# A change to a kernel

A Trainium2 kernel in Tile for eight cores. Each change is traced through the code before it is run; then its result is given, and at the end why.

## The inputs

From the reference program:

~~~python
kernel_name = 'mk_seq_postln_d2_jaxref_r8_17c5dd'
~~~

The reference program's inputs, by name, type and shape, before any split over the cores:

~~~text
L0_attn_x: bfloat16 [4, 512, 128]
L0_attn_Wq: bfloat16 [128, 128]
L0_attn_bq: bfloat16 [128]
L0_attn_Wk: bfloat16 [128, 32]
L0_attn_bk: bfloat16 [32]
L0_attn_Wv: bfloat16 [128, 32]
L0_attn_bv: bfloat16 [32]
L0_attn_ln_g: bfloat16 [128]
L0_attn_ln_b: bfloat16 [128]
L0_attn_Wo: bfloat16 [128, 128]
L0_attn_bo: bfloat16 [128]
L0_ffn_gate_w: bfloat16 [8, 128]
L0_ffn_w1: bfloat16 [8, 128, 704]
L0_ffn_w2: bfloat16 [8, 704, 128]
L0_ffn_w3: bfloat16 [8, 128, 704]
L1_attn_Wq: bfloat16 [128, 64]
L1_attn_Wk: bfloat16 [128, 64]
L1_attn_Wv: bfloat16 [128, 128]
L1_ffn_W1: bfloat16 [128, 512]
L1_ffn_b1: bfloat16 [512]
L1_ffn_quantum_phases: bfloat16 [512]
L1_ffn_quantum_weights_real: bfloat16 [512]
L1_ffn_quantum_weights_imag: bfloat16 [512]
L1_ffn_W2: bfloat16 [512, 128]
L1_ffn_b2: bfloat16 [128]
~~~

## The kernel

This version passes the check below. Lines that stand in the diff are not repeated here, as marked.

~~~python
import math
from concourse import bass, mybir
from concourse.libnrt import ArmIdentity, get_dma_mask_from_physical
ACT = mybir.ActivationFunctionType
ALU = mybir.AluOpType
AX = mybir.AxisListType.X
BF = mybir.dt.bfloat16
FH = mybir.dt.float16
F32 = mybir.dt.float32
I32 = mybir.dt.int32
# ... lines 11 to 16 stand in the diff
    return {"L0_attn_x": (("core_a", "core_b"), None, None)}
def _physical():
    table = {}
    for k in range(128):
        a = ArmIdentity(k, n=128)
        table[a.logical] = a.pa
    return table
def _mask(src, dst):
    return get_dma_mask_from_physical(src.phys, dst.phys)
def kernel(tc, ins, outs):
    nc = tc.nc
    out = outs[0]
    ins = {k: a[tuple(slice(None) for _ in a.shape)] for k, a in ins.items()}
    pas = _physical()
    x = ins["L0_attn_x"][0]
    v, g, s, pe = nc.vector, nc.gpsimd, nc.scalar, nc.tensor
    with (
        tc.tile_pool(name="const", bufs=1) as cp,
        tc.tile_pool(name="work", bufs=1) as wp,
        tc.tile_pool(name="rot", bufs=3) as rp,
        tc.tile_pool(name="psS", bufs=2, space=PSUM) as psS,
        tc.tile_pool(name="psO", bufs=2, space=PSUM) as psO,
        tc.tile_pool(name="psM", bufs=2, space=PSUM) as psM,
    ):
        def big(dt=F32):
            n = 1024 if dt == F32 else 2048
            return psS.tile([128, n], dt, tag="S", name="S")
        def mid(dt=F32):
            n = 512 if dt == F32 else 1024
            return psM.tile([128, n], dt, tag="M", name="M")
        xt = cp.tile([128, 4, 128], BF, name="xt")
        nc.sync.dma_start(out=xt[:], in_=x.rearrange("(p j) d -> p j d", j=4))
        wq = cp.tile([128, 128], BF, name="wq")
# ... lines 50 to 64 stand in the diff
        nc.sync.dma_start(out=lng[:], in_=ins["L0_attn_ln_g"].unsqueeze(1))
        lnb = cp.tile([128, 1], BF, name="lnb")
# ... lines 67 to 93 stand in the diff
                nc.sync.dma_start(out=w2m[r0:r0 + 64, 2 * i + half, :], in_=w2rows[k * 128 + r0:k * 128 + r0 + 64, :])
        wq1 = cp.tile([128, 64], BF, name="wq1")
        nc.sync.dma_start(out=wq1[:], in_=ins["L1_attn_Wq"][:, :])
        wk1 = cp.tile([128, 64], BF, name="wk1")
        nc.sync.dma_start(out=wk1[:], in_=ins["L1_attn_Wk"][:, :])
        wv1 = cp.tile([128, 128], BF, name="wv1")
# ... lines 100 to 201 stand in the diff
            pe.matmul(fp[:, 128:256], lhsT=lnbB[:], rhs=wo[:], start=True, stop=False)
# ... lines 203 to 212 stand in the diff
            sp = big()
            spv = sp[:].rearrange("p (g c) -> p g c", g=2)
            for gi in range(2):
                gg = 2 * gp + gi
                pe.matmul(
                    spv[:, gi, 0:4 * w].rearrange("p (h q) -> p h q", h=4),
                    lhsT=kT[32 * gg:32 * gg + 32, kb * 128:(kb + 1) * 128],
# ... lines 220 to 251 stand in the diff
        def transpose_to(dst, src):
            tp = mid(FH)
            pe.transpose(tp[:, 0:128], src, idh[:])
            v.tensor_copy(dst, tp[:, 0:128])
        def post_attn(t):
            rc = rp.tile([128, 16], F32, tag="rc", name="rc")
            v.reciprocal(rc[:], ovw[t][:, :, 8])
            o = rp.tile([128, 128], FH, tag="o", name="o")
            v.tensor_tensor(
# ... lines 261 to 276 stand in the diff
            v.memset(lg[:, 4:8], -3.0e38)
            v.tensor_copy(lg[:, 0:4], lp[:, 0:4])
            m8 = rp.tile([128, 8], F32, tag="m8", name="m8")
            v.max(m8[:], lg[:])
# ... lines 281 to 286 stand in the diff
            v.tensor_tensor(d[:, 2:3], d[:, 2:3], d[:, 3:4], ALU.subtract)
            c2 = rp.tile([128, 4], F32, tag="c2", name="c2")
            v.tensor_scalar(c2[:], lg[:, 0:4], m8[:, 1:2], d[:, 3:4], ALU.is_ge, ALU.mult)
            v.tensor_scalar(cw[:, t, :], lg[:, 0:4], m8[:, 0:1], d[:, 2:3], ALU.is_ge, ALU.mult)
            v.tensor_tensor(cw[:, t, :], cw[:, t, :], c2[:], ALU.add)
# ... lines 292 to 313 stand in the diff
                for e in range(e0, e1 + 1):
                    rhs = w2[:, k, :] if e0 == e1 else w2m[:, e, :]
                    pe.matmul(
# ... lines 317 to 372 stand in the diff
            s1, s2 = cc.sems
            for arm in tc.SwitchCoreId([ENG.Pool], n=128):
                peer = pas[arm.logical ^ 1]
                mk = _mask(arm.pa, peer)
                cc.remote_dma(x2R[:], x2T[:], remote_sem=s1, pid=peer.pnc, routing_id=peer.rid, dma_engine_mask=mk)
                cc.wait_inc(s1, mk.bit_count(), acquire=[x2R[:]])
            blocks = [(x2T, 0), (x2R, 0), (x2T, 1), (x2R, 1)]
            q1p = mid()
            pe.matmul(q1p[0:64, 0:256], lhsT=wq1[:], rhs=x2T[:].rearrange("d t q -> d (t q)"), start=True, stop=True)
            q1 = wp.tile([64, 256], FH, name="q1")
            v.tensor_copy(q1[:], q1p[0:64, 0:256])
# ... lines 384 to 389 stand in the diff
                s.activation(k1[:, o, :, :], kp1[0:64, 0:256].rearrange("d (t q) -> d t q", t=2), ACT.Copy)
                vp1 = mid()
                for t in range(2):
                    pe.matmul(vp1[:, t * 128:(t + 1) * 128], lhsT=src[:, t, :], rhs=wv1[:], start=True, stop=True)
                v.tensor_copy(v1[:, o::2, 0:128], vp1[:, 0:256].rearrange("p (t d) -> p t d", t=2))
            p1 = wp.tile([128, 2, 2, 256], BF, name="p1")
            for t in range(2):
                sp = big()
                w = 256 - 128 * t
                for o in range(2):
                    pe.matmul(sp[:, o * 512:o * 512 + w], lhsT=k1[:, o, t, :], rhs=q1[:, t * 128:256], start=True, stop=True)
                s.activation(
                    p1[:, t, :, 0:w], sp[:].rearrange("p (o c) -> p o c", o=2)[:, :, 0:w], ACT.Exp, scale=0.125)
                v.tensor_tensor(p1[:, t, 0, 0:128], p1[:, t, 0, 0:128], tri[:, 0:128], ALU.mult)
                v.tensor_tensor(p1[:, t, 1, 0:128], p1[:, t, 1, 0:128], omask[:], ALU.mult)
            x3 = wp.tile([128, 2, 128], FH, name="x3")
            x3T = wp.tile([128, 2, 128], FH, name="x3T")
            for t in range(2):
                o1 = psO.tile([128, 512], F32, tag="O", name="O")
                n = 0
                for kt in range(t + 1):
                    for o in range(2):
                        pe.matmul(
                            o1[:, 0:129], lhsT=p1[:, kt, o, (t - kt) * 128:(t - kt) * 128 + 128], rhs=v1[:, 2 * kt + o, 0:129],
                            start=n == 0, stop=n == 2 * t + 1,
                        )
                        n += 1
                rc = rp.tile([128, 1], F32, tag="rc1", name="rc1")
# ... lines 418 to 425 stand in the diff
            cyc = cp.tile([128, 2, 4], F32, name="cyc")
            ncy = cp.tile([128, 2, 4], I32, name="ncy")
            sc = cp.tile([128, 2, 4], F32, name="sc")
            I2P = 1.0 / (2 * math.pi)
            TWO_PI = 2 * math.pi * (1 - 1e-6)
            v.tensor_scalar(cyc[:, 0, :], th, I2P, None, ALU.mult)
            v.tensor_scalar(cyc[:, 1, :], th, I2P, 0.25, ALU.mult, ALU.add)
            v.tensor_copy(ncy[:], cyc[:])
            v.tensor_tensor(cyc[:], cyc[:], ncy[:], ALU.subtract)
            s.activation(sc[:], cyc[:], ACT.Sin, scale=TWO_PI)
            amp = cp.tile([128, 4], F32, name="amp")
            v.tensor_tensor(amp[:], sc[:, 1, :], wre, ALU.mult)
            am2 = cp.tile([128, 4], F32, name="am2")
            v.tensor_tensor(am2[:], sc[:, 0, :], wim, ALU.mult)
            v.tensor_tensor(amp[:], amp[:], am2[:], ALU.add)
            v.scalar_tensor_tensor(amp[:], amp[:], 0.1, wim, ALU.mult, ALU.mult)
            thc = cp.tile([128, 4], F32, name="thc")
            v.scalar_tensor_tensor(thc[:], b1f, 0.1 * I2P, cyc[:, 0, :], ALU.mult, ALU.add)
            thr = cp.tile([128, 4], F32, name="thr")
            v.tensor_scalar(thr[:], thc[:], TWO_PI, None, ALU.mult)
            act = wp.tile([128, 4, 2, 128], FH, name="act")
            for t in range(2):
                hp = mid()
                for k in range(4):
                    pe.matmul(hp[:, k * 128:(k + 1) * 128], lhsT=fw1[:, k * 128:(k + 1) * 128], rhs=x3T[:, t, :], start=True, stop=True)
                n = rp.tile([128, 4, 128], I32, tag="ni", name="ni")
                w = rp.tile([128, 4, 128], F32, tag="wr", name="wr")
                sn = rp.tile([128, 4, 128], BF, tag="sn", name="sn")
                u = rp.tile([128, 4, 128], FH, tag="u", name="u")
                hv = hp[:, 0:512].rearrange("p (k q) -> p k q", k=4)
                for k in range(4):
                    v.tensor_scalar(n[:, k, :], hv[:, k, :], 0.1 * I2P, thc[:, k:k + 1], ALU.mult, ALU.add)
                v.scalar_tensor_tensor(w[:], hv, 0.1 * I2P, n[:], ALU.mult, ALU.subtract)
                for k in range(4):
                    s.activation(sn[:, k, :], w[:, k, :], ACT.Sin, scale=TWO_PI, bias=thr[:, k:k + 1])
                for k in range(4):
                    v.scalar_tensor_tensor(u[:, k, :], sn[:, k, :], amp[:, k:k + 1], hv[:, k, :], ALU.mult, ALU.add)
                    v.tensor_scalar(act[:, k, t, :], u[:, k, :], b1f[:, k:k + 1], 0.0, ALU.add, ALU.max)
                yp = psO.tile([128, 512], F32, tag="O", name="O")
                pe.matmul(yp[:, 0:128], lhsT=ones[0:1, 0:128], rhs=fb2[:], start=True, stop=False)
                for k in range(4):
# ... lines 467 to 473 stand in the diff
                if r:
                    for t in range(2):
                        cc.remote_dma(
                            fin[:, r // 2, t, r % 2, :], fin[:, 0, t, 0, :], remote_sem=s2,
                            pid=root.pnc, routing_id=root.rid, dma_engine_mask=_mask(arm.pa, root),
                        )
                else:
                    total = sum(2 * _mask(pas[arm.logical + q], root).bit_count() for q in range(1, 8))
                    cc.wait_inc(s2, total, acquire=[fin[:]])
        with tc.If(nc.sync.partition_id() == 0):
            for b in range(4):
                nc.sync.dma_start(
                    out=out[b].rearrange("(t p c) d -> p t (c d)", t=2, c=2),
                    in_=fin[:, b].rearrange("p t c d -> p t (c d)"),
                )
~~~

## The check

Each version is built for the chip and then run in the instruction-level simulator with its race detector on. The run must end, and the outputs must be finite and agree with the reference within bounds. A version can fail by a data race, a semaphore race, a deadlock, NaN or inf, wrong values, a read of memory that it has not written, or a refusal by the build. The simulator fills memory that was never written with NaN and refuses most reads of bytes that still belong to an earlier tile. Tile gives a tile its slot at its first write; tiles of one tag take their slots in the order in which the code first writes them, while other ready work may be reordered; a deadlock over slots is found when the kernel is built. The race detector takes semaphore waits and drains, with what follows from them, as order. Queue order serves between TensorE's matmuls and transposes, except in the row-tile case below; on another engine it does not order a compute instruction's write after an earlier compute instruction's read, whatever the distance. It also counts as data races, when nothing orders them, two engines on one PSUM bank and 32-partition quadrant, reads included; two matmuls from different row tiles of one tiling mode into one bank and quadrant; and two Pool instructions in which different Q7 cores both read or both write the same 16 partitions, the cores being counted from each operand's start partition. A wait on an engine's compute instruction covers its earlier compute instructions. Most reads of SBUF or PSUM bytes last written under another tensor's name are refused, padding included.

## Change 1, to the kernel above

~~~diff
--- before.py
+++ after.py
@@ -11,6 +11,7 @@
 PSUM = bass.MemoryType.PSUM
 ENG = mybir.EngineType
 EPS = 1e-5
+TLIM = 75.0
 NCHUNK = 22
 HID = 704
 def input_shard_spec():
@@ -50,15 +51,20 @@
         s.dma_start(out=wq[:], in_=ins["L0_attn_Wq"][:, :])
         wk4 = cp.tile([128, 4, 32], BF, name="wk4")
         s.dma_start(out=wk4[:], in_=ins["L0_attn_Wk"].unsqueeze(1).to_broadcast([128, 4, 32]))
+        bqr = cp.tile([1, 128], BF, name="bqr")
+        s.dma_start(out=bqr[:], in_=ins["L0_attn_bq"].unsqueeze(0))
+        bkr = cp.tile([1, 4, 32], BF, name="bkr")
+        s.dma_start(out=bkr[:], in_=ins["L0_attn_bk"].unsqueeze(0).unsqueeze(0).to_broadcast([1, 4, 32]))
         wv = cp.tile([128, 32], BF, name="wv")
         s.dma_start(out=wv[:], in_=ins["L0_attn_Wv"][:, :])
-        bqb = cp.tile([128, 1], BF, name="bqb")
-        nc.sync.dma_start(out=bqb[:], in_=ins["L0_attn_bq"].unsqueeze(1))
-        bkb = cp.tile([128, 1], BF, name="bkb")
-        for r in range(4):
-            nc.sync.dma_start(out=bkb[32 * r:32 * r + 32, :], in_=ins["L0_attn_bk"].unsqueeze(1))
-        bvb = cp.tile([128, 32], BF, name="bvb")
-        s.dma_start(out=bvb[:], in_=ins["L0_attn_bv"].unsqueeze(0).to_broadcast([128, 32]))
+        bvr = cp.tile([1, 32], BF, name="bvr")
+        s.dma_start(out=bvr[:], in_=ins["L0_attn_bv"].unsqueeze(0))
+        cs = nc.sync.partition_id() % 2
+        xo = cp.tile([128, 2, 128], BF, name="xo")
+        nc.sync.dma_start(
+            out=xo[:],
+            in_=x.rearrange("(t p two) d -> two p t d", t=2, two=2)[bass.ds(cs, 1)].rearrange("o p t d -> (o p) t d"),
+        )
         wo = cp.tile([128, 128], BF, name="wo")
         nc.sync.dma_start(out=wo[:], in_=ins["L0_attn_Wo"][:, :])
         lng = cp.tile([128, 1], BF, name="lng")
@@ -67,27 +73,17 @@
         nc.sync.dma_start(out=lnb[:], in_=ins["L0_attn_ln_b"].unsqueeze(1))
         bo = cp.tile([1, 128], BF, name="bo")
         nc.sync.dma_start(out=bo[:], in_=ins["L0_attn_bo"].unsqueeze(0))
-        cs = nc.sync.partition_id() % 2
-        xo = cp.tile([128, 2, 128], BF, name="xo")
-        nc.sync.dma_start(
-            out=xo[:],
-            in_=x.rearrange("(t p two) d -> two p t d", t=2, two=2)[bass.ds(cs, 1)].rearrange("o p t d -> (o p) t d"),
-        )
         gwT = cp.tile([128, 4], BF, name="gwT")
         nc.sync.dma_start(out=gwT[:], in_=ins["L0_ffn_gate_w"][0:4, :].rearrange("e d -> d e"))
         w1 = cp.tile([128, 4, HID], BF, name="w1")
         w3 = cp.tile([128, 4, HID], BF, name="w3")
-        for e in range(4):
-            nc.sync.dma_start(out=w1[:, e, :], in_=ins["L0_ffn_w1"][e])
-            nc.sync.dma_start(out=w3[:, e, :], in_=ins["L0_ffn_w3"][e])
+        for e in (0, 2):
+            nc.sync.dma_start(out=w1[:, e:e + 2, :], in_=ins["L0_ffn_w1"][e:e + 2].rearrange("e d h -> d e h"))
+            nc.sync.dma_start(out=w3[:, e:e + 2, :], in_=ins["L0_ffn_w3"][e:e + 2].rearrange("e d h -> d e h"))
         w2 = cp.tile([128, NCHUNK, 128], BF, name="w2")
-        nc.sync.dma_start(
-            out=w2[:],
-            in_=ins["L0_ffn_w2"][0:4].rearrange("e h d -> (e h) d").rearrange("(k p) d -> p k d", p=128),
-        )
+        w2rows = ins["L0_ffn_w2"][0:4].rearrange("e h d -> (e h) d")
+        nc.sync.dma_start(out=w2[:], in_=w2rows.rearrange("(k p) d -> p k d", p=128))
         w2m = cp.tile([128, 4, 128], BF, name="w2m")
-        g.memset(w2m[:], 0.0)
-        w2rows = ins["L0_ffn_w2"][0:4].rearrange("e h d -> (e h) d")
         for i, k in enumerate((5, 16)):
             for half in range(2):
                 r0 = 64 * half
@@ -100,102 +96,101 @@
         nc.sync.dma_start(out=wv1[:], in_=ins["L1_attn_Wv"][:, :])
         fw1 = cp.tile([128, 512], BF, name="fw1")
         nc.sync.dma_start(out=fw1[:], in_=ins["L1_ffn_W1"][:, :])
+        fr = cp.tile([4, 4, 128], BF, name="fr")
+        for i, nm in enumerate(("b1", "quantum_phases", "quantum_weights_real", "quantum_weights_imag")):
+            nc.sync.dma_start(out=fr[:, i, :], in_=ins["L1_ffn_" + nm].rearrange("(k p) -> k p", p=128))
         fw2 = cp.tile([128, 4, 128], BF, name="fw2")
         nc.sync.dma_start(out=fw2[:], in_=ins["L1_ffn_W2"].rearrange("(k p) d -> p k d", p=128))
-        fb = cp.tile([128, 4, 4], BF, name="fb")
-        for i, nm in enumerate(("b1", "quantum_phases", "quantum_weights_real", "quantum_weights_imag")):
-            nc.sync.dma_start(out=fb[:, i, :], in_=ins["L1_ffn_" + nm].rearrange("(k p) -> p k", p=128))
         fb2 = cp.tile([1, 128], BF, name="fb2")
         nc.sync.dma_start(out=fb2[:], in_=ins["L1_ffn_b2"].unsqueeze(0))
-        ones = cp.tile([128, 132], BF, name="ones")
+        ones = cp.tile([128, 258], BF, name="ones")
         g.memset(ones[:], 1.0)
+        blk = cp.tile([128, 16], BF, name="blk")
+        g.affine_select(blk[:], ones[:, 0:16], pattern=[[-8, 16]], compare_op=ALU.is_ge, fill=0.0, base=0, channel_multiplier=1)
+        g.affine_select(blk[:], blk[:], pattern=[[8, 16]], compare_op=ALU.is_ge, fill=0.0, base=7, channel_multiplier=-1)
         idb = cp.tile([128, 128], BF, name="idb")
         g.affine_select(idb[:], ones[:, 0:128], pattern=[[1, 128]], compare_op=ALU.is_equal, fill=0.0, base=0, channel_multiplier=-1)
+        tri = cp.tile([128, 132], BF, name="tri")
+        g.affine_select(tri[:], ones[:, 0:132], pattern=[[1, 132]], compare_op=ALU.is_ge, fill=0.0, base=0, channel_multiplier=-1)
         idh = cp.tile([128, 128], FH, name="idh")
         g.tensor_copy(idh[:], idb[:])
-        tri = cp.tile([128, 132], BF, name="tri")
-        g.affine_select(tri[:], ones[:], pattern=[[1, 132]], compare_op=ALU.is_ge, fill=0.0, base=0, channel_multiplier=-1)
-        tri1 = cp.tile([128, 132], BF, name="tri1")
-        g.affine_select(tri1[:], ones[:], pattern=[[1, 132]], compare_op=ALU.is_ge, fill=0.0, base=-1, channel_multiplier=-1)
-        hm = cp.tile([128, 4], F32, name="hm")
-        hmt = cp.tile([128, 4, 32], F32, name="hmt")
-        g.memset(hmt[:], 0.0)
-        for h in range(4):
-            g.memset(hmt[:, h, 8 * h:8 * h + 8], 1.0)
-        hb = cp.tile([128, 4, 4, 32], BF, name="hb")
-        for r in range(4):
-            g.tensor_copy(hb[:, :, r, :], hmt[:])
+        va = wp.tile([128, 4, 4, 9], FH, name="va")
+        g.memset(va[:], 1.0)
         nhalf = cp.tile([128, 2], F32, name="nhalf")
         g.memset(nhalf[:], -0.5)
         ebase = cp.tile([128, 2], F32, name="ebase")
         g.memset(ebase[:], math.e)
-        pcid = pe.partition_id() % 2
-        vcid = v.partition_id() % 2
-        junk = cp.tile([128, 4, 128], BF, name="junk")
-        v.tensor_tensor(junk[:], hb[:].rearrange("p h r c -> p h (r c)"), idb[:].unsqueeze(1).to_broadcast([128, 4, 128]), ALU.mult)
-        v.tensor_reduce(hm[:], junk[:], axis=AX, op=ALU.add)
-        qs = cp.tile([128, 4], F32, name="qs")
-        v.tensor_scalar(qs[:], hm[:], 1.0 / math.sqrt(8.0), None, ALU.mult)
-        qb = cp.tile([128, 4], F32, name="qb")
-        bqf = cp.tile([128, 1], F32, name="bqf")
-        v.tensor_copy(bqf[:], bqb[:])
-        v.tensor_scalar(qb[:], qs[:], bqf[:], None, ALU.mult)
-        bkf = cp.tile([128, 1], F32, name="bkf")
-        v.tensor_copy(bkf[:], bkb[:])
-        cmask = cp.tile([128, 64], BF, name="cmask")
-        v.tensor_copy(
-            cmask[:],
-            tri[:, 0:130].rearrange("p (i two) -> p i two", two=2)[:, 0:64, bass.ds(vcid, 1)].rearrange("p i o -> p (i o)"),
-        )
-        omask = cp.tile([128, 128], BF, name="omask")
-        v.tensor_copy(omask[:], tri1[:, bass.ds(vcid, 128)])
-        xT = wp.tile([128, 512], BF, name="xT")
-        xTp = mid(BF)
-        for j in range(4):
-            pe.transpose(xTp[:, j * 128:(j + 1) * 128], xt[:, j, :], idb[:])
-        xTv = xT[:].rearrange("d (p j) -> d j p", j=4)
-        v.tensor_copy(xTv[:, 0:2, :], xTp[:, 0:256].rearrange("d (j p) -> d j p", j=2))
-        s.activation(xTv[:, 2:4, :], xTp[:, 256:512].rearrange("d (j p) -> d j p", j=2), ACT.Copy)
-        qp = mid()
-        pe.matmul(
-            qp[:, 0:256], lhsT=wq[:],
-            rhs=xT[:].rearrange("d (i two) -> d i two", two=2)[:, :, bass.ds(pcid, 1)].rearrange("d i o -> d (i o)"),
-            start=True, stop=True,
-        )
-        kp = big()
-        pe.matmul(kp[:, 0:512], lhsT=wk4[:].rearrange("d r c -> d (r c)"), rhs=xT[:], start=True, stop=True)
-        vp = big()
-        for kb in range(4):
-            pe.matmul(vp[:, kb * 32:(kb + 1) * 32], lhsT=xT[:, kb * 128:(kb + 1) * 128], rhs=wv[:], start=True, stop=True)
-        qz = wp.tile([128, 4, 256], FH, name="qz")
-        kT = wp.tile([128, 512], FH, name="kT")
-        v.tensor_scalar(kT[:, 0:256], kp[:, 0:256], bkf[:], None, ALU.add)
-        for h in range(4):
-            if h % 2:
-                v.tensor_scalar(qz[:, h, :], qp[:, 0:256], qs[:, h:h + 1], qb[:, h:h + 1], ALU.mult, ALU.add)
-            else:
-                s.activation(qz[:, h, :], qp[:, 0:256], ACT.Identity, scale=qs[:, h:h + 1], bias=qb[:, h:h + 1])
-        v.tensor_scalar(kT[:, 256:512], kp[:, 256:512], bkf[:], None, ALU.add)
-        va = wp.tile([128, 4, 4, 9], FH, name="va")
-        v.memset(va[:], 1.0)
-        v.tensor_tensor(
-            va[:, :, :, 0:8],
-            vp[:, 0:128].rearrange("p (k h d) -> p k h d", k=4, h=4),
-            bvb[:].rearrange("p (h d) -> p h d", h=4).unsqueeze(1).to_broadcast([128, 4, 4, 8]),
-            ALU.add,
-        )
-        wg = cp.tile([128, 128], F32, name="wg")
+        tri1 = cp.tile([128, 132], BF, name="tri1")
+        g.affine_select(tri1[:], ones[:, 0:132], pattern=[[1, 132]], compare_op=ALU.is_ge, fill=0.0, base=-1, channel_multiplier=-1)
+        for i in range(2):
+            g.memset(w2m[64:128, 2 * i, :], 0.0)
+            g.memset(w2m[0:64, 2 * i + 1, :], 0.0)
+        avg = cp.tile([128, 128], FH, name="avg")
+        g.memset(avg[:], 1.0 / 128)
         lngf = cp.tile([128, 1], F32, name="lngf")
         g.tensor_copy(lngf[:], lng[:])
+        wg = cp.tile([128, 128], F32, name="wg")
         g.tensor_scalar(wg[:], wo[:], lngf[:], None, ALU.mult)
         wgh = cp.tile([128, 128], FH, name="wgh")
         g.tensor_copy(wgh[:], wg[:])
         lnbB = cp.tile([128, 128], BF, name="lnbB")
         g.tensor_copy(lnbB[:], lnb[:].to_broadcast([128, 128]))
-        avg = cp.tile([128, 128], FH, name="avg")
-        g.memset(avg[:], 1.0 / 128)
         wc = cp.tile([128, 128], FH, name="wc")
         xr = cp.tile([128, 2, 128], F32, name="xr")
+        pcid = pe.partition_id() % 2
+        vcid = v.partition_id() % 2
+        hm = cp.tile([128, 4], F32, name="hm")
+        hmq = cp.tile([128, 4], F32, name="hmq")
+        cmask = cp.tile([128, 64], BF, name="cmask")
+        omask = cp.tile([128, 128], BF, name="omask")
+        bqk = cp.tile([128, 2], F32, name="bqk")
+        xT = wp.tile([128, 512], BF, name="xT")
+        qz = wp.tile([128, 4, 256], FH, name="qz")
+        kT = wp.tile([128, 512], FH, name="kT")
+        oacc = [psO.tile([128, 512], F32, tag="O", name="O") for _ in range(2)]
+        ovw = [o[:, 0:144].rearrange("p (a b) -> p a b", b=9) for o in oacc]
+        def prologue():
+            v.tensor_reduce(hm[:], blk[:].rearrange("p (r h) -> p h r", h=4), axis=AX, op=ALU.add)
+            v.tensor_scalar(hmq[:], hm[:], 1.0 / math.sqrt(8.0), None, ALU.mult)
+            bp = mid()
+            pe.matmul(bp[:, 0:1], lhsT=bqr[:], rhs=ones[0:1, 0:1], start=True, stop=True)
+            pe.matmul(bp[:, 1:2], lhsT=bkr[:].rearrange("o r c -> o (r c)"), rhs=ones[0:1, 0:1], start=True, stop=True)
+            xTp = mid(BF)
+            for j in range(4):
+                pe.transpose(xTp[:, j * 128:(j + 1) * 128], xt[:, j, :], idb[:])
+            xTv = xT[:].rearrange("d (p j) -> d j p", j=4)
+            v.tensor_copy(xTv[:, 0:2, :], xTp[:, 0:256].rearrange("d (j p) -> d j p", j=2))
+            s.activation(xTv[:, 2:4, :], xTp[:, 256:512].rearrange("d (j p) -> d j p", j=2), ACT.Copy)
+            v.tensor_copy(bqk[:], bp[:, 0:2])
+            qk = big()
+            pe.matmul(
+                qk[:, 0:256], lhsT=wq[:],
+                rhs=xT[:].rearrange("d (i two) -> d i two", two=2)[:, :, bass.ds(pcid, 1)].rearrange("d i o -> d (i o)"),
+                start=True, stop=True,
+            )
+            wkf = wk4[:].rearrange("d r c -> d (r c)")
+            pe.matmul(qk[:, 512:768], lhsT=wkf, rhs=xT[:, 0:256], start=True, stop=True)
+            kp = mid()
+            pe.matmul(kp[:, 0:256], lhsT=wkf, rhs=xT[:, 256:512], start=True, stop=True)
+            vp = mid()
+            for kb in range(4):
+                pe.matmul(vp[:, kb * 32:(kb + 1) * 32], lhsT=xT[:, kb * 128:(kb + 1) * 128], rhs=wv[:], start=True, stop=False)
+                pe.matmul(vp[:, kb * 32:(kb + 1) * 32], lhsT=ones[0:1, 0:128], rhs=bvr[:], start=False, stop=True)
+            def qmask(t):
+                v.scalar_tensor_tensor(
+                    qz[:, :, t * 128:(t + 1) * 128],
+                    qk[:, t * 128:(t + 1) * 128].unsqueeze(1).to_broadcast([128, 4, 128]), bqk[:, 0:1],
+                    hmq[:].unsqueeze(2).to_broadcast([128, 4, 128]), ALU.add, ALU.mult,
+                )
+            qmask(0)
+            s.activation(kT[:, 0:256], qk[:, 512:768], ACT.Identity, bias=bqk[:, 1:2])
+            v.tensor_copy(
+                cmask[:],
+                tri[:, 0:130].rearrange("p (i two) -> p i two", two=2)[:, 0:64, bass.ds(vcid, 1)].rearrange("p i o -> p (i o)"),
+            )
+            v.tensor_copy(va[:, :, :, 0:8], vp[:, 0:128].rearrange("p (k h d) -> p k h d", k=4, h=4))
+            qmask(1)
+            v.tensor_scalar(kT[:, 256:512], kp[:, 0:256], bqk[:, 1:2], None, ALU.add)
         def fold_wo():
             fp = mid()
             pe.matmul(fp[:, 0:128], lhsT=avg[:], rhs=wgh[:], start=True, stop=True)
@@ -203,10 +198,11 @@
             pe.matmul(fp[:, 128:256], lhsT=ones[0:1, 0:128], rhs=bo[:], start=False, stop=True)
             v.tensor_tensor(wc[:], wg[:], fp[:, 0:128], ALU.subtract)
             v.tensor_tensor(xr[:], xo[:], fp[:, 128:256].unsqueeze(1).to_broadcast([128, 2, 128]), ALU.add)
-        oacc = [psO.tile([128, 512], F32, tag="O", name="O") for _ in range(2)]
-        ovw = [o[:, 0:144].rearrange("p (a b) -> p a b", b=9) for o in oacc]
         first = [True, True]
-        def attn_chunk(t, kb, gp):
+        chunks = [(t, kb, gp) for t in range(2) for kb in range(2 * t + 2) for gp in range(2)]
+        sps = {}
+        def scores(i):
+            t, kb, gp = chunks[i]
             half = kb == 2 * t + 1
             w = 64 if half else 128
             q0 = t * 128 + (64 if half else 0)
@@ -220,32 +216,39 @@
                     rhs=qz[32 * gg:32 * gg + 32, :, q0:q0 + w],
                     start=True, stop=True,
                 )
+            sps[i] = spv
+        def expo(i):
+            t, kb, gp = chunks[i]
+            w = 64 if kb == 2 * t + 1 else 128
             pt = rp.tile([128, 2, 4 * w], BF, tag=f"p{w}", name="pt")
-            s.activation(pt[:], spv[:, :, 0:4 * w], ACT.Exp)
+            s.activation(pt[:], sps[i][:, :, 0:4 * w], ACT.Exp)
             ptv = pt[:].rearrange("p g (h q) -> p (g h) q", h=4)
             if kb >= 2 * t:
                 d = ptv[:, :, 0:64]
                 v.tensor_tensor(d, d, cmask[:].unsqueeze(1).to_broadcast([128, 8, 64]), ALU.mult)
+            sps[i] = ptv
+        def attv(i):
+            t, kb, gp = chunks[i]
+            half = kb == 2 * t + 1
+            w = 64 if half else 128
             for j in range(8):
-                hh = 8 * gp + j
-                last = half and hh == 15
                 pe.matmul(
-                    ovw[t][128 - w:128, hh, :],
-                    lhsT=ptv[:, j, :], rhs=va[:, kb, j % 4, :],
+                    ovw[t][128 - w:128, 8 * gp + j, :],
+                    lhsT=sps[i][:, j, :], rhs=va[:, kb, j % 4, :],
                     start=first[t], stop=half, skip_group_check=True,
                 )
                 first[t] = False
-        def layer_norm(dst, src, tag):
+        def stats(src):
             st = rp.tile([128, 6], F32, tag="st", name="st")
             mv = rp.tile([128, 2], F32, tag="mv", name="mv")
             rs = rp.tile([128, 1], F32, tag="rs", name="rs")
             v.bn_stats(st[:], src)
             v.bn_aggr(mv[:], st[:])
-            g.tensor_scalar(rs[:], mv[:, 1:2], EPS, None, ALU.add)
-            g.tensor_tensor(rs[:], rs[:], nhalf[:, 0:1], ALU.pow)
-            if dst is not None:
-                v.tensor_scalar(dst, src, mv[:, 0:1], rs[:], ALU.subtract, ALU.mult)
-            return rs
+            v.tensor_scalar(mv[:, 1:2], mv[:, 1:2], EPS, None, ALU.add)
+            g.tensor_tensor(rs[:], mv[:, 1:2], nhalf[:, 0:1], ALU.pow)
+            return mv, rs
+        def norm(dst, src, mr):
+            v.tensor_scalar(dst, src, mr[0][:, 0:1], mr[1][:], ALU.subtract, ALU.mult)
         x1 = wp.tile([128, 2, 128], FH, name="x1")
         x1T = wp.tile([128, 2, 128], FH, name="x1T")
         cw = wp.tile([128, 2, 4], F32, name="cw")
@@ -261,16 +264,29 @@
                 o[:].rearrange("p (a b) -> p a b", b=8), ovw[t][:, :, 0:8],
                 rc[:].unsqueeze(2).to_broadcast([128, 16, 8]), ALU.mult,
             )
+            yield
+            st = rp.tile([128, 6], F32, tag="st", name="st")
+            mv = rp.tile([128, 2], F32, tag="mv", name="mv")
+            rs = rp.tile([128, 1], F32, tag="rs", name="rs")
             oT = rp.tile([128, 128], FH, tag="oT", name="oT")
-            transpose_to(oT[:], o[:])
-            rs = layer_norm(None, o[:], "a")
+            tp = mid(FH)
+            pe.transpose(tp[:, 0:128], o[:], idh[:])
+            v.bn_stats(st[:], o[:])
+            v.bn_aggr(mv[:], st[:])
+            v.tensor_scalar(mv[:, 1:2], mv[:, 1:2], EPS, None, ALU.add)
+            g.tensor_tensor(rs[:], mv[:, 1:2], nhalf[:, 0:1], ALU.pow)
+            v.tensor_copy(oT[:], tp[:, 0:128])
+            yield
             ap = mid()
             pe.matmul(ap[:, 0:128], lhsT=oT[:], rhs=wc[:], start=True, stop=True)
             xp = rp.tile([128, 128], F32, tag="xp", name="xp")
             v.scalar_tensor_tensor(xp[:], ap[:, 0:128], rs[:], xr[:, t, :], ALU.mult, ALU.add)
-            layer_norm(x1[:, t, :], xp[:], "b")
+            mr = stats(xp[:])
+            yield
+            norm(x1[:, t, :], xp[:], mr)
+            yield
             transpose_to(x1T[:, t, :], x1[:, t, :])
-        def gate(t):
+            yield
             lp = mid()
             pe.matmul(lp[:, 0:4], lhsT=x1T[:, t, :], rhs=gwT[:], start=True, stop=True)
             lg = rp.tile([128, 8], F32, tag="lg", name="lg")
@@ -281,6 +297,7 @@
             d = rp.tile([128, 4], F32, tag="d", name="d")
             v.tensor_tensor(d[:, 0:1], m8[:, 1:2], m8[:, 0:1], ALU.subtract)
             g.tensor_tensor(d[:, 1:2], ebase[:, 0:1], d[:, 0:1], ALU.pow)
+            yield
             v.tensor_scalar(d[:, 2:3], d[:, 1:2], 1.0, None, ALU.add)
             v.reciprocal(d[:, 2:3], d[:, 2:3])
             v.tensor_tensor(d[:, 3:4], d[:, 1:2], d[:, 2:3], ALU.mult)
@@ -292,22 +309,39 @@
         w1f = w1[:].rearrange("d e h -> d (e h)")
         w3f = w3[:].rearrange("d e h -> d (e h)")
         hT = wp.tile([128, 2, NCHUNK, 128], BF, name="hT")
-        h1s = wp.tile([128, NCHUNK, 128], BF, name="h1s")
-        h3s = wp.tile([128, NCHUNK, 128], BF, name="h3s")
         groups = [(k, min(4, NCHUNK - k)) for k in range(0, NCHUNK, 4)]
-        def up(dst, wf, t, k0, n):
-            for k in range(n):
-                c = (k0 + k) * 128
-                pe.matmul(dst[:, k * 128:(k + 1) * 128], lhsT=wf[:, c:c + 128], rhs=x1T[:, t, :], start=True, stop=True)
-        def moe_up_early(t):
-            for k0, n in groups:
-                for wf, dst in ((w1f, h1s), (w3f, h3s)):
-                    hp = mid()
-                    up(hp, wf, t, k0, n)
-                    v.tensor_copy(dst[:, k0:k0 + n, :], hp[:, 0:n * 128].rearrange("p (k q) -> p k q", k=n))
-        yacc = [None, None]
-        def down(t, k0, n):
+        ups, yacc, accs = {}, {}, {}
+        x2 = wp.tile([128, 2, 128], FH, name="x2")
+        x2T = wp.tile([128, 2, 128], FH, name="x2T")
+        x2R = wp.tile([128, 2, 128], FH, name="x2R")
+        seq = [(t, gi) for t in range(2) for gi in range(6)]
+        def up(i):
+            t, gi = seq[i]
+            k0, n = groups[gi]
+            hp = big()
+            for b, wf in ((0, w1f), (512, w3f)):
+                for k in range(n):
+                    c = (k0 + k) * 128
+                    pe.matmul(hp[:, b + k * 128:b + (k + 1) * 128], lhsT=wf[:, c:c + 128], rhs=x1T[:, t, :], start=True, stop=True)
+            ups[i] = hp
+        def gated(i):
+            t, gi = seq[i]
+            k0, n = groups[gi]
+            hp = ups[i]
+            si = rp.tile([128, 512], BF, tag="si", name="si")
+            s.activation(si[:, 0:n * 128], hp[:, 0:n * 128], ACT.Silu)
+            v.tensor_tensor(
+                hT[:, t, k0:k0 + n, :].rearrange("p k q -> p (k q)"), si[:, 0:n * 128],
+                hp[:, 512:512 + n * 128], ALU.mult,
+            )
+        def down(i):
+            t, gi = seq[i]
+            k0, n = groups[gi]
+            if gi == 0:
+                yacc[t] = psO.tile([128, 512], F32, tag="O", name="O")
+                accs[t] = x1[:, t, :]
             y = yacc[t]
+            done = []
             for k in range(k0, k0 + n):
                 lo, hi = k * 128, (k + 1) * 128
                 e0, e1 = lo // HID, (hi - 1) // HID
@@ -317,56 +351,67 @@
                         y[:, e * 128:(e + 1) * 128], lhsT=hT[:, t, k, :], rhs=rhs,
                         start=lo <= e * HID, stop=hi >= (e + 1) * HID, skip_group_check=True,
                     )
-        def moe_rest_early(t):
-            yacc[t] = psO.tile([128, 512], F32, tag="O", name="O")
-            for k0, n in groups:
-                s.activation(h1s[:, k0:k0 + n, :], h1s[:, k0:k0 + n, :], ACT.Silu)
-                v.tensor_tensor(hT[:, t, k0:k0 + n, :], h1s[:, k0:k0 + n, :], h3s[:, k0:k0 + n, :], ALU.mult)
-                down(t, k0, n)
-        def moe_direct(t):
-            yacc[t] = psO.tile([128, 512], F32, tag="O", name="O")
-            for k0, n in groups:
-                hp = big()
-                up(hp[:, 0:512], w1f, t, k0, n)
-                up(hp[:, 512:1024], w3f, t, k0, n)
-                si = rp.tile([128, 512], BF, tag="si", name="si")
-                s.activation(si[:, 0:n * 128], hp[:, 0:n * 128], ACT.Silu)
-                v.tensor_tensor(
-                    hT[:, t, k0:k0 + n, :].rearrange("p k q -> p (k q)"), si[:, 0:n * 128],
-                    hp[:, 512:512 + n * 128], ALU.mult,
-                )
-                down(t, k0, n)
-        x2 = wp.tile([128, 2, 128], FH, name="x2")
-        x2T = wp.tile([128, 2, 128], FH, name="x2T")
-        x2R = wp.tile([128, 2, 128], FH, name="x2R")
-        def combine(t):
-            y = yacc[t]
-            acc = x1[:, t, :]
-            for e in range(4):
-                nx = rp.tile([128, 128], F32, tag="xp", name="xp")
-                v.scalar_tensor_tensor(nx[:], y[:, e * 128:(e + 1) * 128], cw[:, t, e:e + 1], acc, ALU.mult, ALU.add)
-                acc = nx[:]
-            layer_norm(x2[:, t, :], acc, "c")
-            transpose_to(x2T[:, t, :], x2[:, t, :])
-        with tc.manual_schedule(engines={ENG.Activation}):
-            for kb in range(2):
-                for gp in range(2):
-                    attn_chunk(0, kb, gp)
-            fold_wo()
-            post_attn(0)
-            gate(0)
-            for kb in range(4):
-                for gp in range(2):
-                    attn_chunk(1, kb, gp)
+                    if hi >= (e + 1) * HID:
+                        done.append(e)
+            return done
+        def combine(t, e):
+            nx = rp.tile([128, 128], F32, tag="xp", name="xp")
+            v.scalar_tensor_tensor(nx[:], yacc[t][:, e * 128:(e + 1) * 128], cw[:, t, e:e + 1], accs[t], ALU.mult, ALU.add)
+            accs[t] = nx[:]
+        def drive(gen):
+            if gen is not None:
+                return next(gen, None)
+        order = {ENG.PE, ENG.Activation, ENG.DVE}
+        with tc.manual_schedule(engines=order):
+            prologue()
+            scores(0)
+            scores(1)
+            chain = None
+            for i in range(12):
+                expo(i)
+                if i + 2 < 12:
+                    scores(i + 2)
+                attv(i)
+                if i == 1:
+                    fold_wo()
+                if i == 3:
+                    chain = post_attn(0)
+                drive(chain)
             s.preload_act_table(ACT.Silu)
-            moe_up_early(0)
-            post_attn(1)
-            gate(1)
-            moe_rest_early(0)
-            combine(0)
-            moe_direct(1)
-            combine(1)
+            for _ in chain:
+                pass
+            chain = post_attn(1)
+            drive(chain)
+            up(0)
+            pend = {}
+            drive(chain)
+            fin_chain = None
+            for i in range(12):
+                if i + 1 < 12:
+                    if i + 1 == 6:
+                        for _ in chain:
+                            pass
+                    up(i + 1)
+                gated(i)
+                if i < 6:
+                    drive(chain)
+                if i:
+                    t = seq[i - 1][0]
+                    for e in down(i - 1):
+                        pend.setdefault(t, []).append(e)
+                        combine(t, e)
+                    if i == 6:
+                        mr = stats(accs[0])
+                    if i == 7:
+                        norm(x2[:, 0, :], accs[0], mr)
+                    if i == 8:
+                        transpose_to(x2T[:, 0, :], x2[:, 0, :])
+            for e in down(11):
+                combine(1, e)
             s.preload_act_table(ACT.Exp)
+            mr = stats(accs[1])
+            norm(x2[:, 1, :], accs[1], mr)
+            transpose_to(x2T[:, 1, :], x2[:, 1, :])
         fin = wp.tile([128, 4, 2, 2, 128], BF, name="fin")
         cc_cm = tc.collective(replica_groups=[list(range(8))], sems=2, shared_outs=[x2R[:], fin[:]])
         with cc_cm as cc:
@@ -384,6 +429,7 @@
             k1 = wp.tile([64, 2, 2, 128], FH, name="k1")
             v1 = wp.tile([128, 4, 132], BF, name="v1")
             v.memset(v1[:, :, 128:132], 1.0)
+            v.tensor_copy(omask[:], tri1[:, bass.ds(vcid, 128)])
             for src, o in ((x2T, 0), (x2R, 1)):
                 kp1 = mid()
                 pe.matmul(kp1[0:64, 0:256], lhsT=wk1[:], rhs=src[:].rearrange("d t q -> d (t q)"), start=True, stop=True)
@@ -418,8 +464,11 @@
                 v.reciprocal(rc[:], o1[:, 128:129])
                 xp = rp.tile([128, 128], F32, tag="xp", name="xp")
                 v.scalar_tensor_tensor(xp[:], o1[:, 0:128], rc[:], x2[:, t, :], ALU.mult, ALU.add)
-                layer_norm(x3[:, t, :], xp[:], "d")
+                norm(x3[:, t, :], xp[:], stats(xp[:]))
                 transpose_to(x3T[:, t, :], x3[:, t, :])
+            fb = cp.tile([128, 4, 4], BF, name="fb")
+            for i, nm in enumerate(("b1", "quantum_phases", "quantum_weights_real", "quantum_weights_imag")):
+                nc.sync.dma_start(out=fb[:, i, :], in_=ins["L1_ffn_" + nm].rearrange("(k p) -> p k", p=128))
             fbf = cp.tile([128, 4, 4], F32, name="fbf")
             v.tensor_copy(fbf[:], fb[:])
             b1f, th, wre, wim = (fbf[:, i, :] for i in range(4))
@@ -467,7 +516,7 @@
                     pe.matmul(yp[:, 0:128], lhsT=act[:, k, t, :], rhs=fw2[:, k, :], start=False, stop=k == 3)
                 xp = rp.tile([128, 128], F32, tag="xp", name="xp")
                 v.tensor_tensor(xp[:], yp[:, 0:128], x3[:, t, :], ALU.add)
-                layer_norm(fin[:, 0, t, 0, :], xp[:], "e")
+                norm(fin[:, 0, t, 0, :], xp[:], stats(xp[:]))
             for arm in tc.SwitchCoreId([ENG.Pool], n=128):
                 r = arm.logical % 8
                 root = pas[arm.logical - r]
~~~

### Trace

1. The hunks, in order.
- `TLIM` is a constant that no printed line uses.
- Bias loads: `bqr`, `bkr`, `bvr` become one-partition rows, and the `xo` load moves up.
- `w1`/`w3` load in expert pairs. The full `g.memset(w2m[:], 0.0)` goes, and the loads into its halves stay.
- Constants: `fr`, `blk`, `va` on Pool, `tri`/`tri1`, and four half-height `w2m` memsets. `hb`, `junk`, `qs` go.
- `prologue()` uses tag M for `bp`, `xTp`, `kp`, `vp` and tag S for `qk`.
- Attention splits into `scores`/`expo`/`attv`; `post_attn` becomes a generator that absorbs `gate`.
- The expert layer becomes `up`/`gated`/`down`/`combine` with `yacc` in tag O; `h1s`/`h3s` go.
- `manual_schedule` now covers PE, Activation and DVE.
- `omask` and the `fb` load move into the collective; `layer_norm` becomes `stats` and `norm`.

2. Bias rows. `bk` of 32 becomes [1,1,32], then [1,4,32], and "o r c -> o (r c)" gives [1,128]. `bp[:, 0:1]` is lhsT [1,128] times `ones[0:1, 0:1]`, giving [128,1], and `bqk` copies both columns. In `vp`, each 32-column group starts, adds `bvr`, and stops before the next start. A later start clears bits and not data, as the Trainium skill says in its PSUM page, so finished columns stay. This closes.

3. Head mask. `blk` keeps p-8j>=0 and then 7+8j-p>=0, so column j is one for p in 8j..8j+7. With j=4r+h, the reduction over r gives `hm[p,h]`=1 where (p%32)//8=h. For p=37, j=4, r=1, h=0, and 37%32=5 agrees. `qmask` then gives (q+bq)*hm/sqrt(8), the old value. Its two tensor inputs are one PSUM and one SBUF operand, which is legal.

4. `w2m` values. The loop loads rows 0:64 of slots 0 and 2, and rows 64:128 of slots 1 and 3. The new memsets are `g.memset(w2m[64:128, 2 * i, :], 0.0)` and `g.memset(w2m[0:64, 2 * i + 1, :], 0.0)`. Together they cover every byte once. k=5 spans 640..767, so expert 0 ends at row 64; k=16 spans 2048..2175 with the boundary 2112, again row 64. Values are right, and no byte stays unwritten.

5. Do these half-height Pool writes sit safely beside their Pool neighbours? Pool in program order there reads: `g.affine_select(tri1[:], ones[:, 0:132], ...)` on 128 partitions, then the memset on `w2m[64:128, 0, :]`, the one on `w2m[0:64, 1, :]`, the same pair again for slots 2 and 3, then `g.memset(avg[:], 1.0 / 128)` on 128 partitions. By the check's rule, cores count from the operand's start partition. For `tri1` and `avg`, core 4 writes partitions 64-79. For `w2m[64:128, ...]`, core 0 writes partitions 64-79. These are different cores writing the same 16 partitions.

6. Does a wait order those writes? `tri1`, `w2m` and `avg` are three tensors with no shared bytes. `tri1` reads `ones`; the memsets read nothing and `avg` reads nothing. The `w2m` slices touched by DMA are other halves, and even a whole-tile wait on those loads would be a wait on DMA, not on Pool. So no data dependency asks for a Pool wait between them. The Trainium skill's GPSIMD page says consecutive Pool instructions are not a barrier between Q7 cores: a core starts N+1 when its own share of N ends. Core 0 may thus begin the memset on 64-79 while core 4 still writes `tri1` there.

7. Could the rule mean only equal bytes? The check includes two reads, which cannot conflict over bytes, so it concerns the partitions. The removed memset covered all 128 partitions from 0, and the other printed Pool operands also start at partition 0; their cores agree. The half memsets starting at 64 are new in this respect. Pool is outside `order`, so other ready work may sit next to them, but that work is full-height too (`blk`, `idb`, `va`, `nhalf`) and conflicts alike. The suspicion stands.

8. PSUM slots in the prologue. M: `bp`, `xTp`, then `kp` takes the slot of `bp` after the `bqk` copy, and `vp` that of `xTp` after both evacuations, which stand earlier in program order. S: `qk`, then `scores(0)` takes the other slot, and `scores(1)` waits for `qmask(1)` and the kT activation. `qk` reads by ScalarE are in its second bank and by VectorE in its first. No cycle.

9. Attention loop. i=0: `expo(0)` frees a slot, `scores(2)` takes it. i=3: chunks 0..3 are all of t=0, so `post_attn(0)` reads a full `oacc[0]`. The drives at i=3..9 exhaust seven parts. i=11: no more scores. `first[t]` starts once, with w=128, covering all partitions. The two row tiles of one `scores` go to different banks. This closes.

10. Expert loop. `up(0)` reads `x1T[:, 0, :]` after the first chain ends; at i=5 the second chain ends before `up(6)` reads `x1T[:, 1, :]`. `down(1)` finishes expert 0, `down(2)` 1, `down(4)` 2, `down(5)` 3; i=6 takes `stats`, i=7 `norm`. `yacc[0]` replaces `oacc[0]` and `yacc[1]` replaces `oacc[1]`, both already read. `combine` and the next `down` share a bank, but within one tensor, which Tile serialises. Tag xp holds at most the old sum, the chain's `xp` and the new sum: three of three slots, with each release earlier in program order.

11. Tail. `omask` is copied before its use in the `p1` product, and `tri1` was written long before. `fb` is loaded before `fbf`. `fr` is written and not read. No printed call to `layer_norm` remains. No fault here.

12. Weighing. Arithmetic, slots and schedule close. The fault left is the Pool pair of step 5: half-height memsets from partition 64 beside full-height writes, with no wait printed or implied. Whether the builder adds a wait of its own for core shares is not shown. The forecast is a data race on Pool's partition writes.

Verdict before the run: it fails with a data race (chance of passing: 30 in 100).

### Result

The version passed the check.

## Why change 1 passed

A near version read memory that it had not written, or went out of bounds:

~~~text
concourse.bass_interp.WorkerFailure: Worker process crashed during simulation: 1 (exit code 1), 2 (exit code 1), 3 (exit code 1), 4 (exit code 1), 5 (exit code 1), 6 (exit code 1), 7 (exit code 1), 8 (exit code 1)
Worker 1 raised RuntimeError: Attempt to read data for sbuf tensor w2m_148 (id: 22) accessed memory that's partially uninitialized
(The other workers' errors are in this exception's `raised`, and on stderr.)
~~~

From that version to this one:

~~~diff
--- before.py
+++ after.py
@@ -123,4 +123,7 @@
         tri1 = cp.tile([128, 132], BF, name="tri1")
         g.affine_select(tri1[:], ones[:, 0:132], pattern=[[1, 132]], compare_op=ALU.is_ge, fill=0.0, base=-1, channel_multiplier=-1)
+        for i in range(2):
+            g.memset(w2m[64:128, 2 * i, :], 0.0)
+            g.memset(w2m[0:64, 2 * i + 1, :], 0.0)
         avg = cp.tile([128, 128], FH, name="avg")
         g.memset(avg[:], 1.0 / 128)
~~~

The easiest break was `w2m`. A chunk that spans two experts multiplies by `w2m[:, e, :]`, all 128 partitions, but the loads fill only half of each slot: rows 0:64 of slots 0 and 2, rows 64:128 of slots 1 and 3. The other halves are zeroed by `g.memset(w2m[64:128, 2 * i, :], 0.0)` and `g.memset(w2m[0:64, 2 * i + 1, :], 0.0)`. Every byte then has exactly one writer, and the memsets and loads are disjoint.

The near version lacks only these memsets, and its read of `w2m_148` stops as "partially uninitialized". In the passing kernel before the change, `g.memset(w2m[:], 0.0)` gave those zeros. The deciding rule, from the check and the message, is that most reads, a matmul's of `w2m` among them, need every byte written.

Two of the four half memsets start at partition 64 beside full-height Pool writes, yet no race was reported. The check words this rule by partitions and not by bytes, so sharing no bytes with `tri1` or `avg` does not by itself explain that. A wait that is not printed would explain it; the run does not show one.

On a chip. No chip run of this version is shown, and a pass in the simulator leaves that open.

The trace in hindsight. Steps 5 and 7 count the cores and read the rule as the check words it, by partitions. The weak link is step 6: from "no data dependency asks for a Pool wait between them" it went on as if no wait ordered the writes, though the built instructions and their waits are not printed. Step 12 admits that a wait added by the builder is not shown, and still forecasts the race. That gap should have kept the suspicion at possible, not the forecast.

Step 4 had the real risk and closed it correctly. Step 10 is loose: the second chain has seven parts, two driven before the loop and five at i=0 to 4, so it ends at i=4; at i=5 nothing remains to drain before `up(6)`. Its conclusion stands. Its count for tag xp is too high: the second chain's `xp` is last read by `norm` at i=1, before the first `combine` at i=2, so at most two of the three slots are held at once.

To carry over. When a full memset is narrowed to the parts that the loads leave, check slot by slot that memset and load together cover every byte that the consumer reads. When neighbouring Pool writes start at different partitions, count the cores on each 16 partitions, and do not take the absence of shared bytes as proof that no wait orders them.
